# A change to a kernel

A Trainium2 kernel in raw Bass. Each change is traced through the code before it is run; then its result is given, and at the end why.

## The inputs

The reference program's inputs, by name, type and shape:

~~~text
x: float32 [4, 512, 512]
fside_BxS2xS2_0: float32 [4, 512, 512]
ctx_1024: float32 [4, 512, 256]
L0_attn_w_qa: float32 [512, 384]
L0_attn_q_norm_w: float32 [384]
L0_attn_w_qb: float32 [384, 3072]
L0_attn_w_kva: float32 [512, 192]
L0_attn_kv_norm_w: float32 [128]
L0_attn_w_kvb: float32 [128, 4096]
L0_attn_w_o: float32 [2048, 512]
L0_ffn_router_w: float32 [8, 512]
L0_ffn_w1: float32 [8, 512, 128]
L0_ffn_w2: float32 [8, 128, 512]
L0_ffn_w3: float32 [8, 512, 128]
~~~

## The kernel

This version passes the check below. Parts that the changes do not touch are left out, as marked.

~~~python
import concourse.bass as bass
from concourse import mybir
from contextlib import ExitStack
import math
B, L, D = 4, 512, 512
P = 128
TB = L // P
NT = B * TB
DC = D // P
H, DN, DR, DV = 16, 128, 64, 128
QL, KVL = 384, 128
QC = QL // P
# ... lines 13 to 20 left out
def decoder_layer(nc, x, fside, ctxw, w_qa, q_norm_w, w_qb, w_kva, kv_norm_w, w_kvb, w_o,
# ... lines 22 to 28 left out
    def at(t, off, n):
        return t[:, off:off + n] if isinstance(off, int) else t[:, bass.ds(off, n)]
    x1_dram = nc.dram_tensor("x_after_attention", (B, L, D), fp32, kind="Internal").ap()
    with es:
# ... lines 33 to 36 left out
        scal = es.enter_context(nc.sbuf_tensor("scal", [P, 40], fp32))
        banks = [es.enter_context(nc.psum_tensor(f"bank{i}", [P, 512], fp32)) for i in range(8)]
        half = scal[:, 0:4]
# ... lines 40 to 53 left out
        arena = es.enter_context(nc.sbuf_tensor("arena", [P, ARENA], fp32))
# ... lines 55 to 151 left out
        def rows_of(par, first, n, rows, tile):
            v = at(arena16, place_of(par) + first, n).rearrange("p (a q) -> p a q", a=rows)
            return v[:, :, tile * P:(tile + 1) * P] if isinstance(tile, int) else v[:, :, bass.ds(tile * P, P)]
        def part_ct(par, tile):
            return rows_of(par, 0, CT_N, 2 * (QC + 1), tile)
        def part_cn(par, tile):
            return rows_of(par, CT_N, CN_N, 2, tile)
        def part_kr(par, tile):
            return rows_of(par, CT_N + CN_N, KR_N, 3, tile)
        def ct(par, hl, chunk, tok, n):
            return at(arena16, place_of(par) + ((hl * 4 + chunk) * L + tok), n)
        def cn(par, hl, tile):
            return at(arena16, place_of(par) + (CT_N + (hl * TB + tile) * P), P)
        def kr(par, kind, tok, n):
            return at(arena16, place_of(par) + (CT_N + CN_N + kind * L + tok), n)
        def wq(hl, chunk, head):
            return at(WQ, (hl * QC + chunk) * H * DN + head * DN, DN)
        def wr(hl, chunk, pair):
            return at(WR, (hl * QC + chunk) * H * DR + pair * 2 * DR, 2 * DR)
        def wo(hl, head):
            return at(WO, head * (2 * D) + hl * D, D)
        def ot(gpar, hl, head, tok, n):
            return at(OT, gpar * (2 * GH * L) + head * L + (hl * GH) * L + tok, n)
        def qn(h, hl, tok, n):
            return QN[:, (h * 2 + hl) * L + tok:(h * 2 + hl) * L + tok + n]
        def qr(par, kind, tok, n):
            return QR[:, (par * 3 + kind) * L + tok:(par * 3 + kind) * L + tok + n]
        def pt(hp, hl, kt, q, n):
            o = ((hp * 2 + hl) * TB + kt) * L + q
            return PT[:, o:o + n]
        def walk(eng, pair):
            def prep_of(d):
                n = d + TB
                return n, (n >> 2) & 1, n & 3
            for d in range(3):
                for j in range(2):
                    pair(2 * d + j, j, first=(d + j == 0), prep=prep_of(d))
            with eng.Fori(3, 12) as d:
                prep = prep_of(d)
                for j in range(2):
                    pair(d * 2 + j, j, prep=prep)
            with eng.Fori(12, 15) as d:
                for j in range(2):
                    pair(d * 2 + j, j)
            for j in range(2):
                pair(30 + j, j, last=(j == 1))
        PROJECT = {(0, 6): (4, range(0, 4)), (1, 0): (5, range(4, 6)), (1, 3): (5, range(6, 8)),
                   (1, 5): (4, range(0, 1)), (1, 6): (4, range(1, 5)), (0, 0): (5, range(5, 8))}
        ADD = {(1, 4): 5, (0, 1): 5}
        def started(q):
            return not (isinstance(q, int) and q < 0)
        XALL_AT = XA_AT - (B - 1) * TB * D
        XALL = arena[:, XALL_AT:XALL_AT + NT * D]
        place[0] = 0
        WF = [take(TB * D) for _ in range(2)]
        WC = [take(TB * INNER) for _ in range(2)]
        W1S = take(E * D)
        assert place[0] <= early_free
        W3S = take(E * D)
        W1B, W3B, W2B = (take(E * D, bf16) for _ in range(3))
        moe = place[0]
        NX = [take(TB * D) for _ in range(2)]
        HF = [take(TB * D) for _ in range(2)]
        WSB = [take(D) for _ in range(1)]
        assert place[0] <= XALL_AT
        place[0] = XALL_AT + NT * D
        ones = take(P)
        SG = [take(TB * INNER) for _ in range(2)]
        AG = [take(TB * INNER) for _ in range(2)]
        QX = [take(TB * D, bf16) for _ in range(2)]
        QXT = [take(DC * L, bf16) for _ in range(2)]
        QWT = [take(DC * L, bf16) for _ in range(2)]
        DIAG = [take(2 * D) for _ in range(2)]
        WSB.append(take(D))
        RWN = take(D)
        RT = take(DC * E)
        sm = [take(100) for _ in range(2)]
        AMT = [t[:, 0:32] for t in sm]
        AM = [t[:, 32:40] for t in sm]
        SS, RS = [t[:, 40:44] for t in sm], [t[:, 44:48] for t in sm]
# ... lines 232 to 237 stand in the diff
        XT32, XTB = take(D), take(D, bf16)
        MSG = take(E * FF)
        MH = take(E * FF, bf16)
        MHT = take(E * FF, bf16)
        ms = take(100)
        m6, mmv, mcar, meps, mrs = ms[:, 0:6], ms[:, 6:8], ms[:, 8:9], ms[:, 9:10], ms[:, 10:11]
        SCO, MX, IXF, IOTA, WV, WV2 = (ms[:, 16 + 8 * k:24 + 8 * k] for k in range(6))
        IX = ms[:, 64:72].bitcast(u32)
        DZ, EZ, DEN, P1, P2, mcar2 = (ms[:, 72 + k:73 + k] for k in range(6))
        (wf_in, wc_in, w1_in, w3_in, w2_in, rw_in, w_cast) = (
            sem(n) for n in ("wf_in", "wc_in", "w1_in", "w3_in", "w2_in", "rw_in", "w_cast"))
        x_in = [sem(f"x_in{b}") for b in range(B - 1)]
        late_const = sem("late_const")
        q_stat, q_agg, q_var, q_rstd, q_norm = (sem(n) for n in ("q_stat", "q_agg", "q_var", "q_rstd", "q_norm"))
        c_t, c_max, c_own, c_pow, c_diag, c_bc = (sem(n) for n in ("c_t", "c_max", "c_own", "c_pow", "c_diag", "c_bc"))
        x_q, x_t, x_te, w_q, w_t, w_te = (sem(n) for n in ("x_q", "x_t", "x_te", "w_q", "w_t", "w_te"))
        qx_r, qw_r, v_diag, v_bc, v_own, l_mm, l_out = (
            sem(n) for n in ("qx_r", "qw_r", "v_diag", "v_bc", "v_own", "l_mm", "l_out"))
        w_row, s_row, w_scaled, qx_c, qw_c, x_own, w_own = (
            sem(n) for n in ("w_row", "s_row", "w_scaled", "qx_c", "qw_c", "x_own", "w_own"))
        act_s, act_m, wsb_made, x2_made = sem("act_s"), sem("act_m"), sem("wsb_made"), sem("x2_made")
        rt_t, rt_made = sem("rt_t"), sem("rt_made")
        m_stat, m_agg, m_var, m_rstd, m_norm, m_t, m_t32, m_tb = (
            sem(n) for n in ("m_stat", "m_agg", "m_var", "m_rstd", "m_norm", "m_t", "m_t32", "m_tb"))
        m_sc, m_own, m_dz, m_ez, m_w = (sem(n) for n in ("m_sc", "m_own", "m_dz", "m_ez", "m_w"))
        m_x, m_silu, m_h, m_ht, m_hte, m_y, m_out, y_out = (
            sem(n) for n in ("m_x", "m_silu", "m_h", "m_ht", "m_hte", "m_y", "m_out", "y_out"))
        LIN = ((D, 0), (INNER, 1))
        def batch_of(r, u):
            return (r * 2 + (u + B - 1)) & (B - 1)
        def layer_of(r, l, u):
            return r * 4 + (l * 2 + u)
        def xall(n):
            return at(XALL, n * D, D)
        def later_sync(sp):
            def load_weights(u, l, b, after=None):
                w, s, done = ((fside, WF, wf_in), (ctxw, WC, wc_in))[l]
                if after is not None:
                    sp.wait_ge(w_q, after * TB + TB)
                    sp.wait_ge(done, 32)
                sp.dma_start(s[u].rearrange("p (t n) -> p t n", t=TB),
                             w[b].rearrange("(t p) n -> p t n", p=P)).then_inc(done, 16)
            sp.wait_ge(qn_mm, 2 * NPAIR)
            for l in range(2):
                for u in range(2):
                    load_weights(u, l, batch_of(0, u))
            for c in range(DC):
                sp.dma_start(W1S.rearrange("p (c e f) -> p c e f", c=DC, e=E)[:, c],
                             w1[:, c * P:(c + 1) * P, :].rearrange("e p f -> p e f")).then_inc(w1_in, 16)
            sp.wait_ge(y_added, NPAIR)
            for b in range(B - 1):
                sp.dma_start(at(XALL, b * TB * D, TB * D).rearrange("p (t n) -> p t n", t=TB),
                             x1_dram[b].rearrange("(t p) n -> p t n", p=P)).then_inc(x_in[b], 16)
            sp.dma_start(RWN[0:E, :], router_w).then_inc(rw_in, 16)
            for c in range(DC):
                sp.dma_start(W3S.rearrange("p (c e f) -> p c e f", c=DC, e=E)[:, c],
                             w3[:, c * P:(c + 1) * P, :].rearrange("e p f -> p e f")).then_inc(w3_in, 16)
            sp.wait_ge(w_cast, 1)
            sp.dma_start(W1S.rearrange("p (e n) -> p e n", e=E), w2.rearrange("e p n -> p e n")).then_inc(w2_in, 16)
            for l in range(2):
                for u in range(2):
                    load_weights(u, l, batch_of(1, u), layer_of(0, l, u))
            with sp.Fori(0, NT) as n:
                sp.wait_ge(m_out, n + 1)
                sp.dma_start(out.rearrange("b l n -> (b l) n")[bass.ds(n * P, P), :], xall(n)).then_inc(y_out, 16)
            sp.wait_ge(y_out, 16 * NT)
        def later_pool(pool):
            pool.wait_ge(y_added, NPAIR)
            pool.memset(ones, 1.0).then_inc(late_const, 1)
            with pool.Fori(0, B // 2) as r:
                for u in range(2):
                    pool.wait_ge(q_var, r * 2 + u + 1)
                    pool.tensor_tensor(qrs, qeps, half, ALU.pow).then_inc(q_rstd, 1)
                for wid, l in LIN:
                    nc_ = wid // P
                    for u in range(2):
                        pool.wait_ge(c_max, layer_of(r, l, u) + 1)
                        pool.tensor_tensor(SS[u][:, 0:nc_], AM[u][:, 0:nc_], phalf[:, 0:nc_], ALU.pow).then_inc(c_pow, 1)
                    for u in range(2):
                        li = layer_of(r, l, u)
                        W = WF[u] if l == 0 else WC[u]
                        pool.wait_ge(s_row, li + 1)
                        for t in range(TB):
# ... lines 321 to 326 stand in the diff
                                pool.wait_ge(act_s, (r * 2 + u) * TB + t + 1)
                                pool.tensor_tensor(AG[u][:, t * INNER:(t + 1) * INNER],
                                                   SG[u][:, t * INNER:(t + 1) * INNER],
                                                   HF[u][:, t * D + INNER:(t + 1) * D], ALU.mult).then_inc(act_m, 1)
            pool.wait_ge(l_out, B * 2 * TB)
# ... lines 332 to 342 stand in the diff
            act.wait_ge(w1_in, DC * 16)
            act.activation(W1B, W1S, ACT.Copy).then_inc(w_cast, 1)
            act.wait_ge(w3_in, DC * 16)
            act.activation(W3B, W3S, ACT.Copy).then_inc(w_cast, 1)
            def quantised(r, l, u, kind):
                wid, li = LIN[l][0], layer_of(r, l, u)
                c = wid // P
                made, rounded, tr, te, dst = ((x_q, qx_r, x_t, x_te, QXT), (w_q, qw_r, w_t, w_te, QWT))[kind]
                stride = wid if kind == 0 else D
                rows = (NX[u] if l == 0 else AG[u]) if kind == 0 else HF[u]
                for t in range(TB):
                    act.wait_ge(made, li * TB + t + 1)
                    act.activation(QX[u][:, t * D:t * D + wid], rows[:, t * stride:t * stride + wid], ACT.Copy,
                                   bias=-ROUND).then_inc(rounded, 1)
                for t in range(TB):
                    act.wait_ge(tr, li * TB + t + 1)
                    act.activation(dst[u].rearrange("p (c q) -> p c q", c=DC)[:, 0:c, t * P:(t + 1) * P],
                                   bankb[4 * u + t % 2][:, 0:wid].rearrange("p (c q) -> p c q", c=c),
                                   ACT.Copy).then_inc(te, 1)
            def silu(r, u):
                for t in range(TB):
                    act.wait_ge(l_out, layer_of(r, 0, u) * TB + t + 1)
                    act.activation(SG[u][:, t * INNER:(t + 1) * INNER], HF[u][:, t * D:t * D + INNER], ACT.Silu)\
                        .then_inc(act_s, 1)
            with act.Fori(0, B // 2) as r:
                for l in range(2):
                    for u in range(2):
                        wid, li = LIN[l][0], layer_of(r, l, u)
                        act.wait_ge(v_bc, li * 2 + 2)
                        act.activation(WSB[u][:, 0:wid], banks[4 * u + 3][:, 0:wid], ACT.Copy).then_inc(s_row, 1)
                    for kind in range(2):
                        for u in range(2):
                            quantised(r, l, u, kind)
                    for u in range(2):
                        act.wait_ge(w_row, layer_of(r, l, u) + 1)
                        act.activation(WSB[u], banks[4 * u + 2][:, :], ACT.Copy).then_inc(wsb_made, 1)
                    if l == 0:
                        for u in range(2):
                            silu(r, u)
            act.wait_ge(w2_in, 16)
            act.activation(W2B, W1S, ACT.Copy).then_inc(w_cast, 1)
            def front(n):
                act.wait_ge(m_t, n + 1)
                act.activation(XTB, banks[0][:, :], ACT.Copy).then_inc(m_tb, 1)
                act.activation(XT32, banks[0][:, :], ACT.Copy).then_inc(m_t32, 1)
            def silus(n):
                act.wait_ge(m_x, n + 1)
                for k in range(2):
                    last = act.activation(MSG[:, k * 512:(k + 1) * 512], banks[2 + k][:, :], ACT.Silu)
                last.then_inc(m_silu, 1)
            def evac(n):
                act.wait_ge(m_ht, n + 1)
                act.activation(MHT, bankb[6], ACT.Copy).then_inc(m_hte, 1)
            front(0)
            silus(0)
            front(1)
            with act.Fori(1, NT - 1) as n:
                silus(n)
                evac(n - 1)
                front(n + 1)
            silus(NT - 1)
            evac(NT - 2)
            evac(NT - 1)
        def later_dve(dve):
            def chain(sem_, turn, per):
                k = [0]
                def link(ins):
                    k[0] += 1
                    assert k[0] <= per
                    ins.then_inc(sem_, 1)
                    dve.wait_ge(sem_, turn * per + k[0])
                return link
            def norm_batch(r, u):
                s = r * 2 + u
                X = at(XALL, batch_of(r, u) * TB * D, TB * D)
                for t in range(TB):
                    last = dve.bn_stats(q6[:, 6 * t:6 * t + 6], xall(batch_of(r, u) * TB + t))
                last.then_inc(q_stat, 1)
                dve.wait_ge(q_stat, s + 1)
                dve.memset(qcar, 0.0)
                for t in range(TB):
                    last = dve.bn_aggr(qmv[:, 2 * t:2 * t + 2], q6[:, 6 * t:6 * t + 6])
                last.then_inc(q_agg, 1)
                dve.wait_ge(q_agg, s + 1)
                dve.tensor_scalar(qeps, qmv.rearrange("p (t a) -> p t a", a=2)[:, :, 1], 1e-5, None, ALU.add)\
                    .then_inc(q_var, 1)
                dve.wait_ge(q_rstd, s + 1)
                for t in range(TB):
                    dve.tensor_scalar(NX[u][:, t * D:(t + 1) * D], xall(batch_of(r, u) * TB + t),
                                      qmv[:, 2 * t:2 * t + 1], qrs[:, t:t + 1], ALU.subtract, ALU.mult)\
                        .then_inc(q_norm, 1)
            def scales(r, l, u):
                wid, li = LIN[l][0], layer_of(r, l, u)
                c = wid // P
                link = chain(c_own, li, 5)
                am = AM[u]
                for t in range(2 * TB):
                    a = (TB + t if t < TB else t - TB) * 4
                    dve.wait_ge(c_t, li * 2 * TB + t + 1)
                    dve.tensor_reduce(AMT[u][:, a:a + c], banks[4 * u + t % 2][:, 0:wid].rearrange("p (c q) -> p c q", c=c),
                                      AX.X, ALU.max, apply_absolute_value=True).then_inc(c_bc, 1)
                dve.wait_ge(c_bc, li * 2 * TB + 2 * TB)
                for k in range(2):
                    last = dve.tensor_reduce(am[:, 4 * k:4 * k + c],
                                             AMT[u][:, 16 * k:16 * k + 16].rearrange("p (t c) -> p c t", c=4)[:, 0:c],
                                             AX.X, ALU.max)
                link(last)
                link(dve.tensor_scalar(am, am, 1e-6, None, ALU.max))
                link(dve.reciprocal(am[:, 4:4 + c], am[:, 4:4 + c]))
                dve.tensor_tensor(am[:, 0:c], am[:, 0:c], am[:, 4:4 + c], ALU.mult).then_inc(c_max, 1)
                dve.wait_ge(c_pow, li + 1)
                link(dve.tensor_scalar(SS[u][:, 0:c], SS[u][:, 0:c], 1e-6, None, ALU.max))
                link(dve.reciprocal(RS[u][:, 0:c], SS[u][:, 0:c]))
                for k, v in ((0, RS[u]), (1, SS[u])):
                    for q in range(c):
                        last = dve.tensor_scalar(DIAG[u][:, k * D + q * P:k * D + (q + 1) * P], identf[:, :],
                                                 v[:, q:q + 1], None, ALU.mult)
                last.then_inc(c_diag, 1)
            def quantise(r, l, u, kind):
                wid, li = LIN[l][0], layer_of(r, l, u)
                vlink = chain(*((x_own, w_own)[kind], li, (4, 3)[kind]))
                src = (NX[u] if l == 0 else AG[u]) if kind == 0 else (WF[u] if l == 0 else WC[u])
                dst, sc, made = ((src, XM[u], x_q), (HF[u], WM[u], w_q))[kind]
                m3 = src.rearrange("p (t n) -> p t n", t=TB)
                d3 = dst.rearrange("p (t n) -> p t n", t=TB)
                iv = IV[u]
                if kind == 0:
                    dve.wait_ge(v_bc, li * 2 + 1)
                    for t in range(TB):
                        last = dve.tensor_tensor(d3[:, t, 0:wid], m3[:, t, :], banks[4 * u + 2][:, 0:wid], ALU.mult)
                    vlink(last)
                else:
                    dve.wait_ge(w_scaled, li + 1)
                vlink(dve.tensor_reduce(sc, d3[:, :, 0:wid], AX.X, ALU.max, apply_absolute_value=True))
                vlink(dve.tensor_scalar(sc, sc, 1e-6, 1.0 / QMAX, ALU.max, ALU.mult))
                vlink(dve.reciprocal(iv, sc))
                for t in range(TB):
                    dve.tensor_scalar(d3[:, t, 0:wid], d3[:, t, 0:wid], iv[:, t:t + 1], ROUND,
                                      ALU.mult, ALU.add).then_inc(made, 1)
                if kind == 1:
                    for q in range(TB):
                        last = dve.tensor_scalar(DIAG[u][:, q * P:(q + 1) * P], identf[:, :], WM[u][:, q:q + 1],
                                                 None, ALU.mult)
                    last.then_inc(v_diag, 1)
            def clip(r, l, u, kind):
                wid, li = LIN[l][0], layer_of(r, l, u)
                rounded, done = ((qx_r, qx_c), (qw_r, qw_c))[kind]
                q = QX[u].rearrange("p (t n) -> p t n", t=TB)[:, :, 0:wid]
                dve.wait_ge(rounded, li * TB + TB)
                dve.tensor_scalar(q, q, QMAX, -QMAX, ALU.min, ALU.max).then_inc(done, 1)
            def outputs(r, l, u):
                li = layer_of(r, l, u)
                dve.wait_ge(wsb_made, li + 1)
                dve.wait_ge(qw_r, li * TB + TB)
                for t in range(TB):
                    dve.wait_ge(l_mm, li * TB + t + 1)
# ... lines 499 to 505 stand in the diff
            dve.wait_ge(late_const, 1)
            with dve.Fori(0, B // 2) as r:
                for u in range(2):
                    if u == 1:
                        for b in range(B - 1):
                            dve.wait_ge(x_in[b], 16)
                    norm_batch(r, u)
                for l in range(2):
                    for u in range(2):
                        scales(r, l, u)
                    quantise(r, l, 0, 0)
                    quantise(r, l, 1, 0)
                    clip(r, l, 0, 0)
                    quantise(r, l, 0, 1)
                    clip(r, l, 1, 0)
                    quantise(r, l, 1, 1)
                    clip(r, l, 0, 1)
                    clip(r, l, 1, 1)
# ... lines 524 to 540 stand in the diff
                link(dve.tensor_copy(SCO, banks[1][:, 0:E]))
                dve.memset(mcar2, 0.0)
                link(dve.max(MX, SCO))
                dve.tensor_tensor(DZ, MX[:, 1:2], MX[:, 0:1], ALU.subtract).then_inc(m_dz, 1)
                link(dve.max_index(IX, MX, SCO))
                link(dve.tensor_copy(IXF, IX))
                dve.wait_ge(m_ez, n + 1)
                link(dve.tensor_scalar(DEN, EZ, 1.0, None, ALU.add))
                link(dve.reciprocal(P1, DEN))
                link(dve.tensor_tensor(P2, P1, EZ, ALU.mult))
                dve.tensor_scalar(WV, IOTA, IXF[:, 0:1], P1, ALU.is_equal, ALU.mult)
                dve.tensor_scalar(WV2, IOTA, IXF[:, 1:2], P2, ALU.is_equal, ALU.mult).then_inc(m_w, 1)
                dve.wait_ge(m_w, 2 * n + 1)
                dve.tensor_tensor(WV, WV, WV2, ALU.add).then_inc(m_w, 1)
            def gate(n):
                dve.wait_ge(m_silu, n + 1)
                dve.wait_ge(m_w, 2 * n + 2)
                if not (isinstance(n, int) and n == 0):
                    dve.wait_ge(m_ht, n)
                for e in range(E):
                    o = (e % 4) * FF
                    last = dve.scalar_tensor_tensor(out=MH[:, e * FF:(e + 1) * FF],
                                                    in0=banks[4 + e // 4][:, o:o + FF], scalar=WV[:, e:e + 1],
                                                    in1=MSG[:, e * FF:(e + 1) * FF], op0=ALU.mult, op1=ALU.mult)
                last.then_inc(m_h, 1)
            def add_out(n):
                dve.wait_ge(m_y, n + 1)
                dve.tensor_tensor(xall(n), banks[7][:, :], xall(n), ALU.add).then_inc(m_out, 1)
            dve.wait_ge(late_const, 2)
            dve.wait_ge(rt_t, 1)
            dve.tensor_copy(RT, banks[7][:, 0:DC * E]).then_inc(rt_made, 1)
            norm(0)
# ... lines 573 to 584 stand in the diff
        def later_pe(pe):
            def channels(r, l, u):
                wid, li = LIN[l][0], layer_of(r, l, u)
                W, src = (WF[u], NX[u]) if l == 0 else (WC[u], AG[u])
                pe.wait_ge(wf_in if l == 0 else wc_in, 32 * r + 32)
                if l == 1:
                    pe.wait_ge(l_out, (li - 1) * TB)
                for t in range(2 * TB):
                    if t >= TB:
                        pe.wait_ge(q_norm if l == 0 else act_m, (r * 2 + u) * TB + t - TB + 1)
                    if t >= 2:
                        pe.wait_ge(c_bc, li * 2 * TB + t - 1)
                    for q in range(wid // P):
                        a = (W if t < TB else src)[:, (t % TB) * wid + q * P:(t % TB) * wid + (q + 1) * P]
                        last = pe.transpose(banks[4 * u + t % 2][:, q * P:(q + 1) * P], a, identf[:, :])
                    last.then_inc(c_t, 1)
            def spread(r, l, u):
                wid, li = LIN[l][0], layer_of(r, l, u)
                pe.wait_ge(c_diag, li + 1)
                for k in range(2):
                    pe.matmul(banks[4 * u + 2 + k][:, 0:wid], ones, DIAG[u][:, k * D:k * D + wid],
                              start=True, stop=True).then_inc(v_bc, 1)
            def quantised_t(r, l, u, kind):
                wid, li = LIN[l][0], layer_of(r, l, u)
                clipped, done, te = ((qx_c, x_t, x_te), (qw_c, w_t, w_te))[kind]
                for t in range(TB):
                    if t == 0:
                        pe.wait_ge(clipped, li + 1)
                    if t >= 2:
                        pe.wait_ge(te, li * TB + t - 1)
                    elif kind == 1:
                        pe.wait_ge(x_te, li * TB + TB)
                    for q in range(wid // P):
                        last = pe.transpose(bankb[4 * u + t % 2][:, q * P:(q + 1) * P],
                                            QX[u][:, t * D + q * P:t * D + (q + 1) * P], identb[:, :])
                    last.then_inc(done, 1)
            def layer(r, l, u):
                c, li = LIN[l][0] // P, layer_of(r, l, u)
                pe.wait_ge(v_diag, li + 1)
                pe.matmul(banks[4 * u + 2][:, :], ones, DIAG[u][:, 0:D], start=True, stop=True).then_inc(w_row, 1)
                pe.wait_ge(w_te, li * TB + TB)
                for t in range(TB):
                    if t >= 2:
                        pe.wait_ge(l_out, li * TB + t - 1)
                    for q in range(c):
                        last = pe.matmul(banks[4 * u + t % 2][:, :], QXT[u][:, q * L + t * P:q * L + (t + 1) * P],
                                         QWT[u][:, q * L:(q + 1) * L], start=(q == 0), stop=(q == c - 1))
                    last.then_inc(l_mm, 1)
            pe.wait_ge(late_const, 1)
            with pe.Fori(0, B // 2) as r:
                for l in range(2):
                    for u in range(2):
                        channels(r, l, u)
                    for u in range(2):
                        spread(r, l, u)
                    for kind in range(2):
                        for u in range(2):
                            quantised_t(r, l, u, kind)
                    for u in range(2):
                        layer(r, l, u)
            pe.wait_ge(rw_in, 16)
            pe.wait_ge(x2_made, B)
            for q in range(DC):
                last = pe.transpose(banks[7][:, q * E:(q + 1) * E], RWN[0:E, q * P:(q + 1) * P], identf[0:E, 0:E])
            last.then_inc(rt_t, 1)
            pe.wait_ge(rt_made, 1)
            pe.wait_ge(w_cast, 3)
            def front(n):
                pe.wait_ge(m_norm, n + 1)
                if not (isinstance(n, int) and n == 0):
                    pe.wait_ge(m_t32, n)
                for q in range(DC):
                    last = pe.transpose(banks[0][:, q * P:(q + 1) * P], MXT[:, q * P:(q + 1) * P], identf[:, :])
                last.then_inc(m_t, 1)
            def router(n):
                pe.wait_ge(m_t32, n + 1)
                for q in range(DC):
                    last = pe.matmul(banks[1][:, 0:E], XT32[:, q * P:(q + 1) * P], RT[:, q * E:(q + 1) * E],
                                     start=(q == 0), stop=(q == DC - 1))
                last.then_inc(m_sc, 1)
            def up(n):
                pe.wait_ge(m_tb, n + 1)
                if not (isinstance(n, int) and n == 0):
                    pe.wait_ge(m_h, n)
                for w, bank in ((W1B, 2), (W3B, 4)):
                    for k in range(2):
                        for q in range(DC):
                            o = q * E * FF + k * 512
                            last = pe.matmul(banks[bank + k][:, :], XTB[:, q * P:(q + 1) * P], w[:, o:o + 512],
                                             start=(q == 0), stop=(q == DC - 1))
                last.then_inc(m_x, 1)
            def hidden_t(n):
                pe.wait_ge(m_h, n + 1)
                for e in range(E):
                    last = pe.transpose(bankb[6][:, e * FF:(e + 1) * FF], MH[:, e * FF:(e + 1) * FF], identb[:, :])
                last.then_inc(m_ht, 1)
            def down(n):
                pe.wait_ge(m_hte, n + 1)
                if not (isinstance(n, int) and n == 0):
                    pe.wait_ge(m_out, n)
                for e in range(E):
                    last = pe.matmul(banks[7][:, :], MHT[:, e * FF:(e + 1) * FF], W2B[:, e * D:(e + 1) * D],
                                     start=(e == 0), stop=(e == E - 1))
                last.then_inc(m_y, 1)
            front(0)
            router(0)
            up(0)
            front(1)
            router(1)
            with pe.Fori(1, NT - 1) as n:
                up(n)
                hidden_t(n - 1)
                front(n + 1)
                down(n - 1)
                router(n + 1)
            up(NT - 1)
            hidden_t(NT - 2)
            down(NT - 2)
            hidden_t(NT - 1)
            down(NT - 1)
        block = es.enter_context(nc.Block())
        @block.sync
        def _(sp):
            def load_xa(b):
                src = x[b] if isinstance(b, int) else x[bass.ds(b, 1)].rearrange("a l n -> (a l) n")
                sp.dma_start(XA.rearrange("p (t n) -> p t n", t=TB),
                             src.rearrange("(t p) n -> p t n", p=P)).then_inc(xa_in, 16)
            sp.dma_start(SA.rearrange("p (c n) -> p c n", c=DC)[:, :, 0:QL],
                         w_qa.rearrange("(c p) n -> p c n", p=P)).then_inc(wa_in, 16)
            sp.dma_start(SA.rearrange("p (c n) -> p c n", c=DC)[:, :, QL:AW],
                         w_kva.rearrange("(c p) n -> p c n", p=P)).then_inc(wa_in, 16)
            load_xa(0)
            sp.dma_start(qnw, q_norm_w.rearrange("(c p) -> p c", p=P), allow_slow_non_contiguous=True).then_inc(nw_in, 16)
            sp.dma_start(knw, kv_norm_w.rearrange("(c p) -> p c", p=P), allow_slow_non_contiguous=True).then_inc(nw_in, 16)
            sp.dma_start(SK, w_kvb).then_inc(wk_in, 16)
            sp.dma_start(ROPE, rope_tab).then_inc(tab_in, 16)
            sp.dma_start(SB.rearrange("p (c n) -> p c n", c=QC),
                         w_qb.rearrange("(c p) n -> p c n", p=P)).then_inc(wb_in, 16)
            sp.dma_start(SO.rearrange("p (h n) -> p h n", h=H),
                         w_o.rearrange("(h p) n -> p h n", p=P)).then_inc(wo_in, 16)
            def load_xt(n):
                if not (isinstance(n, int) and n == TB):
                    sp.wait_ge(xn_made, n)
                xf = x.rearrange("b l n -> (b l) n")
                src = xf[n * P:(n + 1) * P, :] if isinstance(n, int) else xf[bass.ds(n * P, P), :]
                sp.dma_start(XT, src).then_inc(xt_in, 16)
            def store_xa(b):
                sp.wait_ge(y_added, 8 * b + 8)
                dst = x1_dram[b] if isinstance(b, int) else x1_dram[bass.ds(b, 1)].rearrange("a l n -> (a l) n")
                sp.dma_start(dst.rearrange("(t p) n -> p t n", p=P),
                             XA.rearrange("p (t n) -> p t n", t=TB)).then_inc(xa_out, 16)
                sp.wait_ge(xa_out, 16 * b + 16)
            for d in range(4):
                load_xt(TB + d)
            with sp.Fori(1, 3) as b:
                load_xt(4 * b + 4)
                load_xt(4 * b + 5)
                load_xt(4 * b + 6)
                store_xa(b - 1)
# ... lines 744 to 749 left out
        def _(pool):
            pool.memset(half, -0.5).then_inc(const_made, 1)
# ... lines 752 to 763 left out
            def prep_rstd(n):
                pool.wait_ge(ln_var, n + 1)
                pool.tensor_tensor(rstd, veps, half[:, 0:1], ALU.pow).then_inc(ln_rstd, 1)
            def prep_norm(n):
                pool.wait_ge(sv_made, n + 1)
                pool.tensor_tensor(srq, sv, half[:, 0:2], ALU.pow).then_inc(srq_pow, 1)
# ... lines 770 to 773 left out
            def rope_sum(i):
                pool.wait_ge(r_rot, i + 1)
                pool.tensor_tensor(RT1, RT1, RT2, ALU.add).then_inc(r_sum, 1)
# ... lines 777 to 809 left out
        def _(act):
            act.preload_act_table_set("exp_and_others")
            def split_head(h, hp):
# ... lines 813 to 822 left out
                for kv in range(2):
                    last = act.activation(HK[:, hp * 512 + kv * 256:hp * 512 + kv * 256 + P],
                                          at(SK, h * 256 + kv * P, P), ACT.Copy, scale=ainv[:, 1 + kv:2 + kv])
                last.then_inc(hw_hi, 1)
            def split_out(h, hp):
                if not (isinstance(h, int) and h < 2):
                    act.wait_ge(hw_o, h - 1)
                act.activation(HO[:, hp * 1024:hp * 1024 + D], at(SO, h * D, D), ACT.Copy,
# ... lines 831 to 841 left out
            def all_heads():
# ... lines 843 to 848 left out
                with act.Fori(0, H // 2 - 1) as hh:
# ... lines 850 to 854 left out
                with act.Fori(H // 2 - 1, H // 2) as hh:
# ... lines 856 to 974 left out
        def _(dve):
# ... lines 976 to 1000 left out
            def split_head(h, hp):
# ... lines 1002 to 1013 left out
                for kv in range(2):
                    o = hp * 512 + kv * 256
                    last = dve.scalar_tensor_tensor(out=HK[:, o + P:o + 2 * P], in0=at(SK, h * 256 + kv * P, P),
# ... lines 1017 to 1019 left out
            def split_out(h, hp):
                dve.wait_ge(ho_hi, h + 1)
                o = hp * 1024
                dve.scalar_tensor_tensor(out=HO[:, o + D:o + 2 * D], in0=at(SO, h * D, D), scalar=ainv[:, 4:5],
# ... lines 1024 to 1035 left out
            def all_heads():
# ... lines 1037 to 1042 left out
                with dve.Fori(0, H // 2 - 1) as hh:
# ... lines 1044 to 1048 left out
                with dve.Fori(H // 2 - 1, H // 2) as hh:
# ... lines 1050 to 1052 left out
            def prep_ln(n):
# ... lines 1054 to 1064 left out
                dve.tensor_scalar(veps, mv[:, 1:2], 1e-5, None, ALU.add).then_inc(ln_var, 1)
# ... lines 1066 to 1072 left out
            def prep_var(n):
                dve.wait_ge(sq_done, n + 1)
                dve.tensor_scalar(sv[:, 0:1], ssq[:, 0:1], ua2[:, 0:1], 1e-6, ALU.mult, ALU.add)
                dve.tensor_scalar(sv[:, 1:2], ssq[:, 1:2], ua2[:, 1:2], 1e-6, ALU.mult, ALU.add).then_inc(sv_made, 1)
# ... lines 1077 to 1079 left out
            def prep_rope(n, tile):
                ps = banks[Y_BANK]
                dve.wait_ge(sq_done, n + 1)
                cos = at(ROPE, tile * 2 * DR, DR)
                sin0 = at(ROPE, (TB + tile) * 2 * DR, DR // 2)
                sin1 = at(ROPE, (TB + tile) * 2 * DR + DR // 2, DR // 2)
# ... lines 1086 to 1090 left out
            def prep_rope_sum(n):
                dve.wait_ge(kr_own, 4 * n + 1)
                dve.tensor_tensor(KF[:, 0:DR], KF[:, 0:DR], KF[:, DR:2 * DR], ALU.add).then_inc(kr_own, 1)
# ... lines 1094 to 1116 left out
            def row_max(G, g):
                n = ((g & 3) + 1) * P
                dve.wait_ge(s_mm, G + 1)
                dve.tensor_reduce(NEGM[:, g % 2:g % 2 + 1], banks[S_BANKS[g % 2]][:, 0:n], AX.X, ALU.max,
# ... lines 1121 to 1161 left out
            def add_y(q):
                dve.wait_ge(y_mm, q + 1)
                dve.wait_ge(xa_in, 16 * (q >> 3) + 16)
                xa = at(XA, (q & 3) * D, D)
                dve.scalar_tensor_tensor(out=xa, in0=banks[Y_BANK][:, :], scalar=sc_y, in1=xa, op0=ALU.mult,
                                         op1=ALU.add).then_inc(y_added, 1)
# ... lines 1168 to 1210 left out
            def largest(dst, src):
                return dve.tensor_reduce(dst, src, AX.X, ALU.max, apply_absolute_value=True)
# ... lines 1213 to 1241 left out
            dve.tensor_reduce(amax[:, 3:4], amaxq, AX.X, ALU.max)
# ... lines 1243 to 1257 left out
        def _(pe):
# ... lines 1259 to 1289 left out
            def all_heads():
# ... lines 1291 to 1294 left out
                with pe.Fori(1, H // 2 - 1) as hh:
# ... lines 1296 to 1298 left out
                with pe.Fori(H // 2 - 1, H // 2) as hh:
# ... lines 1300 to 1523 left out
~~~

## The check

Each version is built for the chip and then run in the instruction-level simulator with its race detector on. The run must end, and the outputs must be finite and agree with the reference within bounds. A version can fail by a data race, a semaphore race, a deadlock, NaN or inf, wrong values, a read of memory that it has not written, or a refusal by the build. The simulator fills memory that was never written with NaN and refuses most reads of bytes that still belong to an earlier tile.

## Change 1, to the kernel above

~~~diff
--- before.py
+++ after.py
@@ -232,6 +232,7 @@
         XM, WM = [t[:, 48:52] for t in sm], [t[:, 52:56] for t in sm]
         IV = [t[:, 56:60] for t in sm]
         q6, qmv, qcar = sm[0][:, 60:84], sm[1][:, 60:68], sm[1][:, 68:69]
+        pcar = sm[0][:, 84:85]
         qeps, qrs = sm[1][:, 70:74], sm[1][:, 74:78]
         place[0] = moe
         MXT = take(D)
@@ -321,6 +322,11 @@
                             last = pool.tensor_tensor(HF[u][:, t * D:t * D + wid], W[:, t * wid:(t + 1) * wid],
                                                       WSB[u][:, 0:wid], ALU.mult)
                         last.then_inc(w_scaled, 1)
+                    if l == 1:
+                        pool.wait_ge(l_out, layer_of(r, 1, 0) * TB + TB)
+                        pool.tensor_tensor(pcar, half[:, 0:1], half[:, 0:1], ALU.mult)
+                        X = at(XALL, batch_of(r, 0) * TB * D, TB * D)
+                        pool.tensor_tensor(X, X, HF[0], ALU.add).then_inc(x2_made, 1)
                     if l == 0:
                         for u in range(2):
                             for t in range(TB):
@@ -332,11 +338,21 @@
             for e in range(E):
                 last = pool.memset(IOTA[:, e:e + 1], float(e))
             last.then_inc(late_const, 1)
-            with pool.Fori(0, NT) as n:
+            def rstd_of(n):
                 pool.wait_ge(m_var, n + 1)
                 pool.tensor_tensor(mrs, meps, half[:, 0:1], ALU.pow).then_inc(m_rstd, 1)
+            def second(n):
                 pool.wait_ge(m_dz, n + 1)
                 pool.tensor_tensor(EZ, eone, DZ, ALU.pow).then_inc(m_ez, 1)
+            rstd_of(0)
+            second(0)
+            rstd_of(1)
+            rstd_of(2)
+            second(1)
+            with pool.Fori(1, NT - 2) as n:
+                rstd_of(n + 2)
+                second(n + 1)
+            second(NT - 1)
         def later_act(act):
             act.preload_act_table_set("silu_and_others")
             act.wait_ge(y_added, NPAIR)
@@ -499,7 +515,7 @@
                     dve.scalar_tensor_tensor(out=HF[u][:, t * D:(t + 1) * D], in0=banks[4 * u + t % 2][:, :],
                                              scalar=XM[u][:, t:t + 1], in1=WSB[u], op0=ALU.mult,
                                              op1=ALU.mult).then_inc(l_out, 1)
-                if l == 1:
+                if l == 1 and u == 1:
                     dve.wait_ge(l_out, li * TB + TB)
                     X = at(XALL, batch_of(r, u) * TB * D, TB * D)
                     dve.tensor_tensor(X, X, HF[u], ALU.add).then_inc(x2_made, 1)
@@ -524,17 +540,21 @@
                     for u in range(2):
                         outputs(r, l, u)
             dve.wait_ge(x2_made, B)
-            def norm(n):
+            def stats(n):
                 dve.bn_stats(m6, xall(n)).then_inc(m_stat, 1)
                 dve.wait_ge(m_stat, n + 1)
                 dve.memset(mcar, 0.0)
                 dve.bn_aggr(mmv, m6).then_inc(m_agg, 1)
                 dve.wait_ge(m_agg, n + 1)
                 dve.tensor_scalar(meps, mmv[:, 1:2], 1e-5, None, ALU.add).then_inc(m_var, 1)
+            def apply(n):
                 dve.wait_ge(m_rstd, n + 1)
                 if not (isinstance(n, int) and n == 0):
                     dve.wait_ge(m_t, n)
                 dve.tensor_scalar(MXT, xall(n), mmv[:, 0:1], mrs, ALU.subtract, ALU.mult).then_inc(m_norm, 1)
+            def norm(n):
+                stats(n)
+                apply(n)
             def route(n):
                 link = chain(m_own, n, 7)
                 dve.wait_ge(m_sc, n + 1)
@@ -573,12 +593,17 @@
             route(0)
             norm(1)
             gate(0)
+            norm(2)
             route(1)
-            with dve.Fori(1, NT - 1) as n:
-                norm(n + 1)
+            with dve.Fori(1, NT - 2) as n:
                 gate(n)
+                stats(n + 2)
                 add_out(n - 1)
+                apply(n + 2)
                 route(n + 1)
+            gate(NT - 2)
+            add_out(NT - 3)
+            route(NT - 1)
             gate(NT - 1)
             add_out(NT - 2)
             add_out(NT - 1)
~~~

### Trace

1. Hunks in order.
 - `pcar = sm[0][:, 84:85]`: a new one-column name in `sm[0]`.
 - Pool, l == 1: waits `l_out`, writes `pcar`, adds `HF[0]` into batch `batch_of(r, 0)` of XALL, increments `x2_made`.
 - Pool tail: the loop over `m_var`/`m_dz` becomes `rstd_of`/`second` in a skewed order.
 - DVE `outputs`: the residual add is kept only for u == 1.
 - DVE `norm` is split into `stats` and `apply`.
 - DVE expert loop: `norm(2)` is hoisted before `route(1)`, the loop runs n = 1..13, and three calls are peeled after it.

2. `pcar`: `sm` is `take(100)`. `q6` ends at column 84, and the other `sm[0]` names end at 60, so column 84 is free. Pool writes it and nothing reads it. `half` is written by Pool's own memset at the start of the kernel. All operands are SBUF, legal for Pool.

3. Pool residual add. The `if l == 1:` sits at the indentation of `if l == 0:`, after the u loop, so it runs once per r. The wait is `layer_of(r, 1, 0) * TB + TB`: 12 for r = 0, 28 for r = 1. `l_out` is incremented only by DVE, four per layer, so 12 means layers 0, 1 and 2 are complete, layer 2 being (l = 1, u = 0). HF[0] is then final.
 X is batch 3 for r = 0 and batch 1 for r = 1. Batch 1 arrives by DMA on `x_in[1]`. DVE waits for all `x_in` in r = 0 before later `l_out` increments, so Pool inherits that order.

4. Does anything overwrite HF[0] during the add? In r = 1 the first writer is Pool's own `pool.tensor_tensor(HF[u][...], W..., WSB..., ALU.mult)`, behind Pool's wait for `c_max`, which DVE increments in r = 1 only after waiting for the `q_rstd` that Pool increments after the add. DVE's `quantise` kind 1 write follows `w_scaled`, which follows that Pool write. The MoE tiles start at `moe`: MXT 512, XT32 512, XTB 256, MSG 1024, MH 512, MHT 512 and ms 100 words make 3428, inside the 4096 words of NX. HF is not touched.

5. `x2_made` now has two incrementing engines: two counts from Pool and two from DVE. Both waits, DVE's and PE's, ask for `B` = 4, the total. Only all four increments can satisfy them, so there is no ambiguous count.

6. Removed on DVE for u == 0: `dve.wait_ge(l_out, li * TB + TB)` and the add. The u == 1 call still waits for a higher count. PE's `channels(1, 0, 1)` writes bank 4 after `channels(1, 0, 0)`, whose t = 4 step waits `q_norm` ≥ 9. That increment follows all DVE `outputs` of r = 0. Unharmed.

7. Pool tail order: rstd 0, second 0, rstd 1, rstd 2, second 1, then n = 1..13 gives rstd 3..15 and second 2..14, then second 15. DVE produces var 0, dz 0, var 1, var 2, dz 1, var 3, dz 2 and so on. The orders match, and every index 0..15 occurs once.

8. DVE counts: gate 0, 1..13, 14, 15; add_out 0..12, 13, 14, 15; route 0, 1, 2..14, 15; norm 0..15. All complete and ascending.
 `mrs`, `meps` and `mmv` are single. `apply(n+1)` precedes `stats(n+2)` on DVE and has waited `m_rstd`, so Pool has read the old `meps`, and the `m_var` that releases Pool's next `mrs` write follows `apply`'s read.

9. Deadlock, n = 1: `gate(1)` needs `m_silu` 2, from `up(1)`, which waits `m_h` 1 (`gate(0)`). `add_out(0)` needs `down(0)`, behind `front(2)`, which waits `m_norm` 3; `norm(2)` has already run. `apply(3)` needs `m_t` 3 from `front(2)`. `route(2)` needs `router(2)`. For a middle n the same holds shifted: `front(n+1)` needs `m_norm` n+2, given in the previous trip. After the loop, `gate(14)`, `add_out(13)` and `route(15)` meet PE's n = 14 trip. No cycle.

10. Banks 2 to 5: `up(n)` waits `m_h` n, after `gate(n-1)`, which itself waited for the silu. Bank 7: `down` waits `m_out`. Bank 0: `front` waits `m_t32`, after both ACT copies. These hold.

11. Bank 1: what keeps `router(n+1)` from overwriting scores before `route(n)` has copied them? `router` waits only `pe.wait_ge(m_t32, n + 1)`. The reader is `dve.tensor_copy(SCO, banks[1][:, 0:E])`. No semaphore from `route` is waited for directly by PE. In the old order, `route(n)` came before `norm(n+1)` on DVE, so `m_norm` n+2, needed by `front(n+1)`, proved the copy done.

12. New order at the first place: DVE issues `gate(0)`, `norm(2)`, `route(1)`. PE reaches `router(2)` through:
 - `up(1)`: `m_tb` 2 and `m_h` 1 (gate 0);
 - `hidden_t(0)`: `m_h` 1;
 - `front(2)`: `m_norm` 3 (apply 2) and `m_t32` 2;
 - `down(0)`: `m_hte` 1, from ACT `evac(0)`, behind `silus(1)`, which needs only `m_x` 2;
 - `router(2)`: `m_t32` 3, from ACT `front(2)`.
 Every DVE event in that list precedes `route(1)`. The copy of bank 1 in `route(1)` is therefore unordered with `router(2)`'s matmul into bank 1.

13. Could a later trip close it? For middle n, DVE runs `apply(n+2)` then `route(n+1)`. PE's `router(n+2)` depends on `gate(n)`, `apply(n+2)`, `add_out(n-1)` (through `down(n)`) and ACT `front(n+2)`. Again all precede `route(n+1)`. With n = 5: `route(6)` reads while `router(7)` may write. `gate(6)`, which would carry `m_w` of `route(6)`, is waited for only by `up(7)`, after `router(7)` in PE order. The last pair, `route(14)` against `router(15)`, is equally open.

14. On likely timing the copy starts right after `apply(2)` and wins against the transposes and ACT copies, so values would probably be right. No semaphore says so, however. The Trainium skill's PSUM page says engines sharing a bank and quadrant must be guarded by semaphores, since the hardware does not arbitrate.

15. Forecast: the residual move, the counts and the Pool order hold up. The hoisted `norm(2)` and the later `apply`-before-`route` order remove the only edge protecting bank 1. The race detector should report PE's `router` write against DVE's `SCO` read, before any wrong value appears.

Verdict before the run: it fails with a data race (chance of passing: 9 in 100).

### Result

The version failed with a data race.

~~~text
PsumBankConflict: PSUM bank conflict (core 0): PE WRITE(bank1) and the earlier DVE READ(bank1) both use PSUM bank 1, partitions 0-31, and nothing orders them: the earlier instruction is DVE instruction #2588 and engine PE is only synchronized with DVE instructions through #2587.
Prior Instruction I-5498 : DVE TensorCopy wait:S[m_sc]>=2 out=[dt.float32@arena_set+23824:[[52200, 128], [1, 8]]] in=[dt.float32@bank1_set:[[512, 128], [1, 8]]]  update:S[m_own]++1
Current Instruction I-12961 :  PE Matmult wait:S[m_t32]>=R[PE_tmp_12940] out=[dt.float32@bank1_set:[[512, 128], [1, 8]]] in=[dt.float32@arena_set+50816:[[52200, 128], [1, 8]], dt.float32@arena_set+20992:[[52200, 128], [1, 128]]] start_tensor_calc=True stop_tensor_calc=False tile_size=(128, 128) tile_position=(0, 0) 
Prior Instruction Traceback:
  File 
~~~

## Trying a fix

Step 12 found this: DVE #2588, waiting `m_sc` >= 2, is `route(1)`'s bank 1 copy; PE's matmul, waiting `m_t32`, is `router`'s, synchronized only through #2587. `router(n)` must wait for `route(n-1)`'s copy, its first of seven `m_own` counts; this keeps the new DVE order.

~~~diff
--- before.py
+++ after.py
@@ -684,4 +684,6 @@
             def router(n):
                 pe.wait_ge(m_t32, n + 1)
+                if not (isinstance(n, int) and n == 0):
+                    pe.wait_ge(m_own, (n - 1) * 7 + 1)
                 for q in range(DC):
                     last = pe.matmul(banks[1][:, 0:E], XT32[:, q * P:(q + 1) * P], RT[:, q * E:(q + 1) * E],
~~~

Each `route` links exactly seven instructions on `m_own`, so count 7(n-1)+1 is the copy of `route(n-1)`, and every later increment follows it on DVE. `route(n)` needs only `router(n)`, an earlier `down` and an earlier `front`, all ahead of `router(n+1)` on PE, so no cycle appears. The remaining risk is a second fault hidden behind the first, in the moved Pool residual or the peeled DVE order; both trace clean. Chance of passing: 88 in 100.

The patched version passed the check.

The run confirms in the simulator, not on a chip, that the patch cures the fault: `router(n)` now waits for the copy, and the residual move and reordered loops stay. It gives up only the unsafe overlap. The forecast's "`route(n)` needs only `router(n)`, an earlier `down` and an earlier `front`" is false: it also needs Pool's `m_rstd` and `m_ez`, and `up(n-1)` through `gate(n-1)`. None of these waits for `router(n+1)`, so no cycle follows.

## Why change 1 failed

The rule that decides the case stands in the Trainium skill's PSUM page: two engines on one bank and quadrant need a semaphore between them. Before the change that order was indirect: DVE issued `route(n)` ahead of `norm(n+1)`, so the `m_norm` that lets `front(n+1)` run proved the copy finished. A chip does not arbitrate, so an overlap there would raise an error or give wrong data.

The trace in hindsight. Step 12 decided it, and step 11 found the lost edge.

One false detail: step 13 says `gate(6)` is "waited for only by `up(7)`". `hidden_t(6)` also waits for `m_h` 7, through `pe.wait_ge(m_h, n + 1)`. It too comes after `router(7)`, so the finding stands. Step 14's "values would probably be right" was a timing guess that the messages do not settle.

In the patched version's run the simulator found no fault in the Pool residual add, the two engines incrementing `x2_made` or the reordered Pool tail, and the run ended without a deadlock.

To carry over. When one engine's instructions are reordered, check every buffer that another engine reuses, and every PSUM bank and quadrant that two engines share, for an order that existed only through the old issue order, here bank 1 through `m_norm`.
